# A change to a kernel

A Trainium2 kernel in raw Bass. Each change is traced through the code before it is run; then its result is given, and at the end why.

## The inputs

From the reference program:

~~~python
kernel_name = 'mk_flamingo_gated_d1_seqx_r4_635fb9'
~~~

The reference program's inputs, by name, type and shape:

~~~text
x: float32 [32, 128, 512]
ctx_512: float32 [32, 128, 128]
g_xattn: float32 [1]
g_ffn: float32 [1]
L0_xattn_Wq: float32 [2048, 512]
L0_xattn_w_kc_q: float32 [16, 128, 384]
L0_xattn_w_kc_kv: float32 [16, 128, 128]
L0_xattn_W_qr: float32 [16, 384, 64]
L0_xattn_W_kr: float32 [16, 128, 64]
L0_xattn_Wo: float32 [512, 2048]
L0_ffn_router: float32 [512, 8]
L0_ffn_w_up_gate: float32 [8, 512, 704]
L0_ffn_w_down: float32 [8, 352, 512]
L0_ffn_shared_w_up_gate: float32 [512, 2816]
L0_ffn_shared_w_down: float32 [1408, 512]
~~~

## The kernel

This version passes the check below. Parts that the changes do not touch are left out, as marked.

~~~python
from contextlib import ExitStack
import concourse.bass as bass
from concourse import mybir
F32 = mybir.dt.float32
BF16 = mybir.dt.bfloat16
I32 = mybir.dt.int32
F16 = mybir.dt.float16
ALU = mybir.AluOpType
ACT = mybir.ActivationFunctionType
AX = mybir.AxisListType
P = 128
NB = 32
S = 128
D = 512
KT = D // P
H = 16
R = 64
DQ = 384
NPAIR = H // 2
UPB = 4
NU = NB * UPB
NG = NB // 2
EPS = 1e-5
RSQRT_SEED = float(0x5F3759DF)
RSQRT_OPS = 11
E = 8
I = 352
CAP = 1280
J = 1408
JT = J // P
SLICE = KT * 2 * P + D
PIECE = SLICE // 2
IT = 3
IW = [P, P, I - 2 * P]
XW = KT * 2 * I + IT * D
XPIECE = XW // 4
TPX = CAP // P
NS = E * TPX
IP = IT * P
TOKEN_MID = NB * S // 2
HI, LO = 0, 1
PASSES = ((HI, HI), (HI, LO), (LO, HI))
FIRST_STEP, LOOP_STEP, LOOPS, LAST_STEP = -24, 16, 5, 135
FFN_FIRST = 98
XS_STEP = 118
BODY = 16
def build(nc, x, kv_t, kv_n, gates, Wq, w_qk, W_qr, W_kr, w_kv, Wo_t, router, tables, w_shared, w_expert,
          route_const, token_ids, out):
    ctx = ExitStack()
    with ctx:
        def sem(name):
            return ctx.enter_context(nc.semaphore(name))
        def bank(name):
            return ctx.enter_context(nc.psum_tensor(name, [P, 512], F32))
        ARENA = 53200
        arena = ctx.enter_context(nc.sbuf_tensor("arena", [P, ARENA], F32))
        taken = [0]
        def words(n):
            at = taken[0]
            taken[0] += (n + 7) // 8 * 8
            assert taken[0] <= ARENA, taken[0]
            return arena[:, at:at + n]
        def halves(region):
            return region.bitcast(BF16)
        table_sb = words(4 * P)
        router_sb = words(KT * E).rearrange("p (t e) -> p t e", t=KT)
# ... lines 67 to 115 left out
        x_ln = words(2 * D).rearrange("p (b n) -> p b n", b=2)
        xn1_rows = [halves(words(D)).rearrange("p (l n) -> p l n", l=2) for _ in range(2)]
# ... lines 118 to 123 left out
        def xT2(b):
            region = xT2_region if b < NB - 1 else k_region[:, 5120:5888]
            return halves(region).rearrange("p (l t n) -> p l t n", l=3, t=KT)
# ... lines 127 to 153 left out
        def reuse(n, r=1):
            at = used[r]
            used[r] += n
            assert used[r] <= spare[r].shape[1], (used, spare[r].shape)
            return spare[r][:, at:at + n]
# ... lines 159 to 187 left out
        o_bank = [bank("o0"), bank("o1")]
        p_bank = bank("p_bank")
        m_bank = bank("m_bank")
        ab_bank = [score_bank[0], score_bank[1], o_bank[0], o_bank[1]]
        def piece_bank(q):
            return score_bank[1] if q % 2 == 1 and q < 6 else p_bank
# ... lines 194 to 198 left out
        x1_d = nc.dram_tensor("x1_d", [NB, S, D], F32, kind="Internal").ap()
        xn2_d = nc.dram_tensor("xn2_d", [NB * S, 2 * D], BF16, kind="Internal").ap()
        y_d = nc.dram_tensor("y_d", [8, S, D], F32, kind="Internal").ap()
        xrow_d = nc.dram_tensor("xrow_d", [E * CAP, D], F32, kind="Internal").ap()
# ... lines 203 to 225 left out
        xn1_hi, xn1_lo = sem("xn1_hi"), sem("xn1_lo")
        xT1_in = [sem("xT1_in0"), sem("xT1_in1")]
        lg_mm, lg_up, xn2_hi = sem("lg_mm"), sem("lg_up"), sem("xn2_hi")
# ... lines 229 to 234 left out
        y_in, y_out = sem("y_in"), sem("y_out")
        gu_mm, silu_done, h_mul, h_hi, h_lo = sem("gu_mm"), sem("silu_done"), sem("h_mul"), sem("h_hi"), sem("h_lo")
        acc_mm, y_done, comb_1, comb_2 = sem("acc_mm"), sem("y_done"), sem("comb_1"), sem("comb_2")
        route_step, masked, ranked, rank_up = sem("route_step"), sem("masked"), sem("ranked"), sem("rank_up")
# ... lines 239 to 253 left out
        def wait(eng, s, c, per, it):
            if it is None:
                if c > 0:
                    eng.wait_ge(s, c)
            else:
                assert c > 0
                eng.wait_ge(s, it * per + c)
        def at(c, per, it):
            return c if it is None else it * per + c
        def run_steps(eng, step, last=LAST_STEP):
            for k in range(-12, LOOP_STEP):
                step(k, None)
            with eng.Fori(0, LOOPS) as it:
                for k in range(LOOP_STEP, LOOP_STEP + BODY):
                    step(k, it)
            for k in range(LOOP_STEP + BODY * LOOPS, last + 1):
                step(k, None)
        def within(i, n):
            return 0 <= i < n
        def head_of(hg, h):
            return 8 * (hg // 2) + 2 * h + hg % 2
        def run_shared(eng, step):
            for v in range(22, 33):
                step(v, None)
            with eng.Fori(0, 2) as it:
                for v in range(33, 55):
                    step(v, it)
            for v in range(77, 89):
                step(v, None)
        def run_experts(eng, step, first=0, last=NS + 3):
            for k in range(first, 6):
                step(k, None)
            with eng.Fori(0, 3) as it:
                for k in range(6, 6 + 2 * TPX):
                    step(k, it)
            for k in range(6 + 6 * TPX, last):
                step(k, None)
        def attention_over(eng):
            for s, c in ((o_mm, NB), (x1_done, NB), (lg_mm, NB), (lg_up, NB), (xn2_ready, NB), (xn2_lo, NB),
                         (ropeN_step, 6 * NG)):
                eng.wait_ge(s, c)
            for p in range(2):
                for s in (x1_out, xn2_out):
                    eng.wait_ge(s[p], 16 * NB // 2)
        @block.sync
        def _(sp):
            def step(k, it):
                m = k % 8
                u = k + 3
                if within(u, NU):
                    wait(sp, share_lo, u + 1, 16, it)
                    if it is not None:
                        sp.sem_inc(turn_begun, 1)
                    sp.dma_start_transpose(pT[u % 4].rearrange("p l (h n) -> p (l h) n", h=4),
                                           share[u % 2].rearrange("p l n -> p (l n)")).then_inc(pT_in[u % 4], 16)
                if m == 1:
                    g = (k + 23) // 8
                    if within(g, NG):
                        wait(sp, ropeT_step, 5 * g, 10, it)
                        sp.dma_start(kvT_raw, kv_t[at(g, 2, it)]).then_inc(kvt_in, 16)
# ... lines 314 to 322 left out
                if m == 3:
                    g = k // 8 + 2
                    if within(g, NG):
                        for s in range(2):
                            wait(sp, xn1_lo, 2 * g + s + 1, 4, it)
                            if it is not None:
                                sp.sem_inc(turn_begun, 1)
                            sp.dma_start_transpose(
                                xT1[g % 2].rearrange("p l t n -> p (l t) n")[:, :, s * S:(s + 1) * S],
                                xn1_rows[s].rearrange("p l n -> p (l n)")).then_inc(xT1_in[g % 2], 16)
                if m == 4:
                    g = k // 8 + 3
                    if within(g, NG) and g > 0:
                        wait(sp, xn1_lo, 2 * g, 4, it)
                        sp.dma_start(x_ln, x_g[at(g, 2, it)]).then_inc(xln_in, 16)
                if m == 5:
                    g = k // 8 - 1
# ... lines 340 to 360 left out
            def turn_xn2(b, it):
                if within(b, NB):
                    wait(sp, lg_mm, b if b < NB - 1 else 0, 4, it)
                    if it is not None:
                        sp.sem_inc(turn_begun, 1)
                    sp.dma_start_transpose(xT2(b).rearrange("p l t n -> p (l t) n"),
                                           xn2_rows[b % 2].rearrange("p l n -> p (l n)")).then_inc(xT2_in[b % 2], 16)
# ... lines 368 to 370 left out
            def load_xs(g, it, parts=range(4)):
                for i in parts:
                    sp.dma_start_transpose(xs[g % 2].rearrange("p l t n -> p (l t) n")[:, :, i * S:(i + 1) * S],
                                           xn2_g[at(g, 2, it), i * S:(i + 1) * S]).then_inc(xs_in[g % 2], 16)
            wo_h = Wo_t.rearrange("(h k) n -> h k n", h=H)
            def load_m(h):
                wait(sp, mf_lo, h - 3, 0, None)
                sp.dma_start(mf_ring[:, h % 4, 0:D], wo_h[h]).then_inc(wo_in[h % 4], 16)
                sp.dma_start(mf_ring[:, h % 4, D:], w_kv[h]).then_inc(wo_in[h % 4], 16)
            def load_wsh(n):
                sp.wait_ge(m_mm, H)
                wait(sp, wsh_lo, n - 2, 0, None)
                sp.dma_start(wsh_raw[:, n % 3, :], w_shared[n // 2, :, (n % 2) * PIECE:(n % 2 + 1) * PIECE])\
                    .then_inc(wsh_in[n % 3], 16)
            def load_wx(n, it):
                wait(sp, wx_lo, n - 1, 8, it)
                sp.dma_start(wx_raw[:, n % 2, :], w_x[at(n // 4, 2, it), n % 4]).then_inc(wx_in[n % 2], 16)
# ... lines 388 to 390 left out
            def load_a(c):
                heads = slice(4 * c, 4 * c + 4)
                sp.dma_start(wqk_sb[:, :, heads, :].rearrange("p t h k -> p t (h k)"), w_qk4[c]).then_inc(wa_in[c], 16)
                sp.dma_start(wqr_sb[:, :, heads, :].rearrange("p t h r -> p t (h r)"), W_qr4[c]).then_inc(wa_in[c], 16)
            load_a(0)
            sp.dma_start(x_ln, x_g[0]).then_inc(xln_in, 16)
            load_a(1)
            step(-23, None)
# ... lines 399 to 416 left out
            run_steps(sp, step, XS_STEP - 1)
            sp.wait_ge(scored, NU // 2 - 4)
            sp.wait_ge(pr_mm, 8 * NG)
            for p in range(2):
                sp.wait_ge(xn2_out[p], 16 * 2)
            for k in range(XS_STEP, LAST_STEP + 1):
                step(k, None)
                if k < XS_STEP + 4:
                    load_xs(0, None, [k - XS_STEP])
            sp.wait_ge(ct_mm, NU)
            turn_xn2(NB - 1, None)
            load_wsh(12)
# ... lines 429 to 485 left out
            def shared_step(v, it):
                g, m = v // JT, v % JT
                if v in (28, 32):
                    sp.wait_ge(y_out, 16 * (12 if v == 28 else 16))
                    sp.dma_start(y_sb, y_t[1] if v == 28 else x1_t[2]).then_inc(y_in, 16)
                if 24 <= v < 32:
                    t = v - 24
# ... lines 493 to 504 left out
            def store_out(t, c, it):
                wait(sp, comb_2, c + 1, 8, it)
                sp.dma_start(out[at(t, 8, it)], y_sb[:, t % 4, :]).then_inc(y_out, 16)
# ... lines 508 to 513 left out
        def _(pe):
            def step(k, it):
# ... lines 516 to 544 left out
                if within(u, NU) and u % 2 == 0:
                    g, b, hg = u // 8, u // 4, u % 4
                    wait(pe, exped, u, 16, it)
                    wait(pe, pr_lo, 6 if u == 0 else 8 * g + 2 * hg + 4, 16, it)
                    cols = slice((b % 2) * S, (b % 2 + 1) * S)
                    for i in range(4):
# ... lines 551 to 558 left out
                if within(q, 8 * NG):
                    g, j = q // 8, q % 8
                    wait(pe, pr_lo, q if q >= 6 else q - 1, 16, it)
                    if q in (0, 1):
                        pe.wait_ge(b_lo, 4 + 4 * q)
# ... lines 564 to 587 left out
            def misc(k, it):
                c = k // 8
                if k % 8 in (7, 1):
                    b = 2 * (c - 1) if k % 8 == 7 else 2 * c - 3
                    if within(b, NB - 2):
                        wait(pe, lg_up, b, 4, it)
                        route(b, m_bank, it)
            def route(b, bank, it):
                wait(pe, xT2_in[b % 2], 16 * (b // 2 + 1), 32, it)
                if b == 0:
                    pe.wait_ge(router_split, 5)
                for n in range(3 * KT):
                    mm = pe.matmul(bank[:, 0:3 * E], lhsT=xT2(b)[:, n // KT, n % KT, :],
                                   rhs=router_w[:, n % KT].rearrange("p w e -> p (w e)"),
                                   start=(n == 0), stop=(n == 3 * KT - 1))
                mm.then_inc(lg_mm, 1)
            def fuse_m(h):
                pe.wait_ge(mf_lo, h + 1)
                if h < 2:
                    pe.wait_ge(b_lo, 5 + h)
                else:
                    pe.wait_ge(m_lo, h - 1)
                for n, (a, w) in enumerate(PASSES):
                    mm = pe.matmul(o_bank[h % 2][:, :], lhsT=mf_w[:, h % 4, a, D:], rhs=mf_w[:, h % 4, w, 0:D],
                                   start=(n == 0), stop=(n == 2))
                mm.then_inc(m_mm, 1)
# ... lines 614 to 639 left out
            pe.wait_ge(const_in, 64)
            def gate_up(v, it, parts=(0, 1)):
                g, m = v // JT, v % JT
                wait(pe, h_mul, v - 1, 22, it)
                if m == 0:
                    wait(pe, xs_in[g % 2], 64 * (g // 2 + 1), 64, it)
                if g == 0:
                    pe.wait_ge(wsh_lo, 2 * (m + 1))
                for c in parts:
                    dst = (gate_bank, up_bank)[c][v % 2]
                    for n in range(3 * KT):
                        t, (a, w) = n // 3, PASSES[n % 3]
                        col = t * 2 * P + c * P
                        mm = pe.matmul(dst[:, :], lhsT=wsh[m][:, a, col:col + P], rhs=xs[g % 2][:, w, t, :],
                                       start=(n == 0), stop=(n == 3 * KT - 1))
                if 1 in parts:
                    mm.then_inc(gu_mm, 1)
            def down(v, it):
                g, m = v // JT, v % JT
                wait(pe, h_lo, v + 1, 22, it)
                for t in range(4):
                    if m == 0 and v > 0:
                        wait(pe, y_done, 4 * g - 3 + t, 8, it)
                    for n, (a, w) in enumerate(PASSES):
                        mm = pe.matmul(acc_bank[t][:, :], lhsT=hsh[v % 2][:, a, t * P:(t + 1) * P],
                                       rhs=wsh[m][:, w, KT * 2 * P:], start=(m == 0 and n == 0),
                                       stop=(m == JT - 1 and n == 2))
                    if v == 8 * JT - 1:
                        mm.then_inc(acc_mm, 1)
                if m == JT - 1 and v < 8 * JT - 1:
                    mm.then_inc(acc_mm, 1)
            for k in range(-12, NU - 1):
                step(k, None)
            gate_up(0, None)
            step(NU - 1, None)
            for k in range(NU, LAST_STEP + 1):
                step(k, None)
            pe.wait_ge(lg_up, NB - 2)
            gate_up(1, None)
            gate_up(2, None, (0,))
            pe.wait_ge(x1_done, NB)
            for b in (NB - 2, NB - 1):
                route(b, o_bank[b % 2], None)
            pe.wait_ge(lg_up, NB)
            down(0, None)
            for v in range(22):
                if v == 4:
                    pe.wait_ge(masked, 1)
                    pe.wait_ge(h_mul, 3)
                    pe.matmul(gate_bank[0][:, 0:N8], lhsT=route_sb[:, 0:P], rhs=mask32, start=True, stop=True)
                    pe.matmul(gate_bank[0][:, N8:2 * N8], lhsT=route_sb[:, P:2 * P], rhs=mask32,
                              start=True, stop=True).then_inc(ranked, 1)
                    down(3, None)
                    pe.wait_ge(rank_up, 1)
                if v == 14:
                    pe.wait_ge(h_mul, 13)
                    pe.wait_ge(onehots, 8)
                    for n in range(2 * NB):
                        mm = pe.matmul(gate_bank[0][:, 0:NS], lhsT=low_is[:, n // NB, n % NB, :],
                                       rhs=high_is[:, n // NB, n % NB, :], start=(n == 0), stop=(n == 2 * NB - 1))
                    mm.then_inc(slots_mm, 1)
                    down(13, None)
                    pe.wait_ge(slots_up, 1)
                if v == 2:
                    gate_up(2, None, (1,))
                if v > 2:
                    gate_up(v, None)
                if v not in (0, 1, 4, 14):
                    down(v - 1, None)
            down(21, None)
            pe.wait_ge(h_mul, 22)
            pe.wait_ge(y_done, 8)
            def expert_step(k, it):
                if within(k, NS):
                    expert_gate_up(k, it)
                if within(k - 2, NS):
                    expert_down(k - 2, it)
            def expert_gate_up(i, it):
                e = i // TPX
                if i % TPX == 0:
# ... lines 720 to 729 left out
            def expert_down(i, it):
                e = i // TPX
                wait(pe, hxT_in[i % 4], 16 * (i // 4 + 1), 80, it)
                wait(pe, xo_up, i - 1, 20, it)
                for j in range(IT):
                    for n, (a, w) in enumerate(PASSES):
                        col = KT * 2 * I + j * D
                        mm = pe.matmul(xd_bank[i % 2][:, :], lhsT=hxT[i % 4][0:IW[j], a, j, :],
                                       rhs=wx[e % 2][0:IW[j], w, col:col + D], start=(j == 0 and n == 0),
                                       stop=(j == IT - 1 and n == 2))
                mm.then_inc(xd_mm, 1)
            run_experts(pe, expert_step, 0, NS)
            pe.wait_ge(xmul, NS - 1)
            gate_up(22, None)
            for k in range(NS, NS + 2):
                expert_step(k, None)
            pe.wait_ge(xmul, NS)
            pe.wait_ge(xo_up, NS)
            def shared_step(v):
                if v < 88:
                    gate_up(v, None)
                down(v - 1, None)
            for v in range(23, 89):
                shared_step(v)
        @block.scalar
        def _(act):
            def step(k, it):
                m = k % 8
                u = k + 4
                if within(u, NU):
                    wait(act, normed, u + 1, 16, it)
                    wait(act, pT_in[(u - 2) % 4], 16 * ((u - 2) // 4 + 1), 64, it)
                    act.copy(share[u % 2][:, HI, :], prob[:, u % 4].rearrange("p h n -> p (h n)"))\
                        .then_inc(share_hi, 1)
                c = k // 8
                if m in (5, 6):
                    b = 2 * (c - 1) + m - 5
                    if within(b, NB):
                        wait(act, xn2_rest, b + 1, 4, it)
                        act.copy(xn2_rows[b % 2][:, 1, :], xn2[:, b % 2, :]).then_inc(xn2_mid, 1)
                if m in (4, 5):
                    b = 2 * (c - 1) + m - 4
                    if within(b, NB):
                        wait(act, xn2_ready, b + 1, 4, it)
                        wait(act, xn2_out[b % 2], 16 * (b // 2), 32, it)
                        wait(act, xT2_in[b % 2], 16 * (b // 2), 32, it)
                        act.copy(xn2_rows[b % 2][:, HI, :], xn2[:, b % 2, :]).then_inc(xn2_hi, 1)
                if m == 2 and within(c + 2, NG):
                    g = c + 2
                    wait(act, xT1_in[(g - 1) % 2], 32 * ((g - 1) // 2 + 1), 32, it)
                    for s in range(2):
                        wait(act, xn1_ready, 2 * g + s + 1, 4, it)
                        act.copy(xn1_rows[s][:, HI, :], x_ln[:, s, :]).then_inc(xn1_hi, 1)
                if k % 2 == 1:
                    exps(k + 6, it)
                u = k + 2
                if within(u, NU):
                    wait(act, ct_mm, u + 1, 16, it)
                    act.copy(cT[u % 2][:, HI].rearrange("p h n -> p (h n)"), ctx_bank[u % 2][:, :]).then_inc(ct_hi, 1)
                if k % 2 == 0:
                    exps(k + 6, it)
                upper_piece(k + 12, it)
                if -12 <= k < -4:
                    for h in (2 * (k + 12), 2 * (k + 12) + 1):
                        act.wait_ge(m_mm, h + 1)
                        act.copy(M_w[:, HI, h, :], o_bank[h % 2][:, :]).then_inc(m_hi, 1)
                    for h in (2 * (k + 12) + 4, 2 * (k + 12) + 5):
                        if h < H:
                            upper_mf(h)
                if it is None and (k - FFN_FIRST) % 2 == 0 and within((k - FFN_FIRST) // 2, 12):
                    split_wsh((k - FFN_FIRST) // 2)
            def exps(u, it):
                if within(u, NU):
                    wait(act, maxed, u + 1, 16, it)
                    for h in range(4):
                        mm = act.activation(prob[:, u % 4, h, :], score_bank[u % 2][:, h * S:(h + 1) * S], ACT.Exp,
                                            bias=neg_max[:, u % 4, h:h + 1], accum_out=den[:, u % 4, h:h + 1])
                    mm.then_inc(exped, 1)
            def upper_mf(h):
                act.wait_ge(wo_in[h % 4], 32 * (h // 4 + 1))
                wait(act, m_mm, h - 3, 0, None)
                act.copy(mf_w[:, h % 4, HI, :], mf_ring[:, h % 4, :]).then_inc(mf_hi, 1)
            def upper_piece(q, it):
                if within(q, 8 * NG):
                    wait(act, pr_mm, q + 1, 16, it)
                    g, j = q // 8, q % 8
                    jp = slice(2 * (j // 2), 2 * (j // 2) + 2)
                    dst = (qT, kT)[j % 2][g % 2]
                    if q == 9:
                        act.wait_ge(b_mm, 4)
                    act.copy(dst[:, HI, jp, :],
                             piece_bank(q)[:, :].rearrange("p (m n) -> p m n", m=2)).then_inc(pr_hi, 1)
            def split_wsh(n):
                act.wait_ge(wsh_in[n % 3], 16 * (n // 3 + 1))
                act.copy(wsh[n // 2][:, HI, (n % 2) * PIECE:(n % 2 + 1) * PIECE], wsh_raw[:, n % 3, :])\
                    .then_inc(wsh_hi, 1)
            def split_wx(n, it):
                e, r = n // 4, n % 4
                wait(act, wx_in[n % 2], 16 * (n // 2 + 1), 64, it)
                if r == 0:
                    wait(act, xd_mm, TPX * (e - 1), 2 * TPX, it)
                act.copy(wx[e % 2][:, HI, r * XPIECE:(r + 1) * XPIECE], wx_raw[:, n % 2, :]).then_inc(wx_hi, 1)
            def upper_a(half):
                act.wait_ge(a_mm, half + 1)
                act.copy(A_w[:, HI, 8 * half:8 * half + 8, :].rearrange("p h r -> p (h r)"),
                         ab_bank[half][:, :]).then_inc(a_hi, 1)
            def upper_wq(h):
                if h % 4 == 0:
                    act.wait_ge(wq_in[h // 4], 16)
                act.copy(Wq_w[h // 8][:, HI, h % 8, :], Wq_sb[:, h, :]).then_inc(wq_hi, 1)
            def upper_b(n):
                act.wait_ge(b_mm, n + 1)
                act.copy(B_w[:, HI, n % KT, (n // KT) * 512:(n // KT + 1) * 512],
                         ab_bank[(n + 2) % 4][:, :]).then_inc(b_hi, 1)
# ... lines 844 to 852 left out
                upper_b(n)
            for h in range(4):
                upper_mf(h)
            act.wait_ge(kr_in, 16)
            act.copy(Kr_w[:, HI, :], kr_stage).then_inc(kr_hi, 1)
            act.wait_ge(const_in, 64)
            act.activation(tanh_sb, gate_sb, ACT.Tanh).then_inc(tanh_done, 1)
            for n in range(4, 8):
                upper_b(n)
            def silu_step(v, it):
                wait(act, gu_mm, v + 1, 22, it)
                act.activation(silu[v % 2], gate_bank[v % 2][:, :], ACT.Silu).then_inc(silu_done, 1)
            run_steps(act, step)
            silu_step(0, None)
            silu_step(1, None)
            attention_over(act)
            for v in range(1, 22):
                if v == 4:
                    act.wait_ge(ranked, 1)
                    act.copy(rt_rank, gate_bank[0][:, 0:N8])
                    act.copy(rt_count, gate_bank[0][:, N8:2 * N8]).then_inc(rank_up, 1)
                if v > 1:
                    silu_step(v, None)
                if v < 6:
                    split_wsh(10 + 2 * v)
                    split_wsh(11 + 2 * v)
                if v == 3:
                    act.wait_ge(gap_done, 1)
# ... lines 881 to 885 left out
            def expert_step(k, it):
                e = (k - 2) // TPX + 1
                if k >= 2 and e < E and (k - 2) % TPX in (0, 2, 4, 6):
                    split_wx(4 * e + (k - 2) % TPX // 2, it)
                if within(k, NS):
                    wait(act, xgate_mm, k + 1, 20, it)
                    act.activation(silu[k % 2][:, 0:I], gate_bank[k % 2][:, 0:I], ACT.Silu).then_inc(xsilu, 1)
                i = k - 2
                if within(i, NS):
                    wait(act, xd_mm, i + 1, 20, it)
                    wait(act, xo_out[i % 4], 16 * (i // 4), 80, it)
                    act.copy(xo[:, i % 4, :], xd_bank[i % 2][:, :]).then_inc(xo_up, 1)
# ... lines 898 to 901 left out
            def shared_step(v, it):
                if 22 < v < 88:
                    silu_step(v, it)
            run_shared(act, shared_step)
        @block.vector
        def _(dve):
            def lower(dst, src, hi):
                return dve.tensor_tensor(dst, src, hi, ALU.subtract)
            def step(k, it):
# ... lines 911 to 913 left out
                def links(*which):
                    if m in (0, 1) and (within(g2, NG) or within(g1, NG)):
                        for i in which:
                            rsqrt_link(i, g2, g1, it)
                if m == 0:
                    if within(g2, NG):
                        wait(dve, stat2, 2 * g2 + 2, 4, it)
                    if within(g1, NG):
                        wait(dve, stat1, 2 * g1 + 2, 4, it)
                u = k + 5
                if within(u, NU):
                    wait(dve, exped, u + 1, 16, it)
                    dve.reciprocal(rden[:, u % 4, :], den[:, u % 4, :]).then_inc(inverted, 1)
                links(*((1,) if m == 0 else ()))
                if k % 2 == 1:
                    row_max(k + 6, it)
                u = k + 4
                if within(u, NU):
                    wait(dve, share_hi, u + 1, 16, it)
                    lower(share[u % 2][:, LO, :], prob[:, u % 4].rearrange("p h n -> p (h n)"),
                          share[u % 2][:, HI, :]).then_inc(share_lo, 1)
                if k % 4 == 3 and within(k // 4, NB):
# ... lines 936 to 938 left out
                    if b == 0:
                        dve.wait_ge(tanh_done, 1)
                    dve.scalar_tensor_tensor(out=x1[b % 4], in0=o_bank[b % 2][:, :], scalar=tanh_sb[:, 0:1],
                                             in1=x1[b % 4], op0=ALU.mult, op1=ALU.add).then_inc(x1_done, 1)
                u = k + 2
                if within(u, NU):
                    wait(dve, ct_hi, u + 1, 16, it)
                    lower(cT[u % 2][:, LO].rearrange("p h n -> p (h n)"), ctx_bank[u % 2][:, :],
                          cT[u % 2][:, HI].rearrange("p h n -> p (h n)")).then_inc(ct_lo, 1)
                links(*((2, 3) if m == 0 else (6,)))
                if k % 2 == 0:
                    row_max(k + 6, it)
                if m == 2 and within(c + 2, NG):
                    for s in range(2):
                        wait(dve, xn1_hi, 2 * (c + 2) + s + 1, 4, it)
                        lower(xn1_rows[s][:, LO, :], x_ln[:, s, :], xn1_rows[s][:, HI, :]).then_inc(xn1_lo, 1)
                if m == 4:
                    norm_2(1, g2, g1, it)
                q = k + 12
                if within(q, 8 * NG):
                    wait(dve, pr_hi, q + 1, 16, it)
                    g, j = q // 8, q % 8
                    jp = slice(2 * (j // 2), 2 * (j // 2) + 2)
                    dst = (qT, kT)[j % 2][g % 2]
                    lower(dst[:, LO, jp, :], piece_bank(q)[:, :].rearrange("p (m n) -> p m n", m=2),
                          dst[:, HI, jp, :]).then_inc(pr_lo, 1)
                links(*((4, 5) if m == 0 else (7, 8, 9, 10, 11)))
                if m == 1:
                    norm_1(g1, it)
                if m == 3:
                    norm_2(0, g2, g1, it)
                if -12 <= k < -4:
                    for h in (2 * (k + 12), 2 * (k + 12) + 1):
                        dve.wait_ge(m_hi, h + 1)
                        lower(M_w[:, LO, h, :], o_bank[h % 2][:, :], M_w[:, HI, h, :]).then_inc(m_lo, 1)
                if m in (0, 2):
                    b = 2 * c - 4 if m == 0 else 2 * c - 3
                    if within(b, NB - 2):
                        logits_of(b, m_bank, it)
                if k % 4 == 3 and within(k // 4, NB):
                    b = k // 4
                    wait(dve, x1_done, b + 1, 4, it)
                    dve.bn_stats(stats[:, b % 2, :], x1[b % 4]).then_inc(stat2, 1)
                if m == 6 and within(c + 3, NG):
                    g = c + 3
                    wait(dve, xln_in, 16 * (g + 1), 32, it)
                    for s in range(2):
                        dve.bn_stats(stats[:, 2 + s, :], x_ln[:, s, :]).then_inc(stat1, 1)
            def logits_of(b, bank, it):
                wait(dve, lg_mm, b + 1, 4, it)
                parts = bank[:, 0:3 * E].rearrange("p (w e) -> p e w", w=3)
                dve.tensor_reduce(logits[:, b, :] if it is None else logits[:, bass.ds(at(b, 4, it), 1), :],
                                  parts if it is None else parts.unsqueeze(1), AX.X, ALU.add).then_inc(lg_up, 1)
            def row_max(u, it):
                if within(u, NU):
                    wait(dve, scored, u // 2 + 1, 8, it)
                    dve.tensor_reduce(neg_max[:, u % 4, :], score_bank[u % 2][:, :].rearrange("p (h n) -> p h n", h=4),
                                      AX.X, ALU.max, negate=True).then_inc(maxed, 1)
            def rsqrt_link(i, g2, g1, it):
                has2, has1 = within(g2, NG), within(g1, NG)
                cols = slice(0 if has2 else 2, 4 if has1 else 2)
                v, y, n = var_eps[:, cols], rstd[:, cols], newton[:, cols]
                if i == 1:
                    for j in range(cols.start, cols.stop):
                        ins = dve.bn_aggr(mean_var[:, j, :], stats[:, j, :])
                    ins.then_inc(rsqrt_step, 1)
                    return
                wait(dve, rsqrt_step, RSQRT_OPS * g1 + i - 1, 2 * RSQRT_OPS, it)
                if i == 2:
# ... lines 1008 to 1022 left out
                elif i == 10:
                    ins = dve.scalar_tensor_tensor(out=n, in0=n, scalar=-0.5 * 0.375 ** 3, in1=y,
                                                   op0=ALU.mult, op1=ALU.mult)
                else:
                    ins = dve.scalar_tensor_tensor(out=y, in0=n, scalar=1.5 * 0.375, in1=y,
                                                   op0=ALU.add, op1=ALU.mult)
                ins.then_inc(rsqrt_step, 1)
            def norm_1(g1, it):
                if within(g1, NG):
                    wait(dve, rsqrt_step, RSQRT_OPS * (g1 + 1), 2 * RSQRT_OPS, it)
                    for s in range(2):
                        dve.tensor_scalar(x_ln[:, s, :], x_ln[:, s, :], mean_var[:, 2 + s, 0:1],
                                          rstd[:, 2 + s:3 + s], ALU.subtract, ALU.mult).then_inc(xn1_ready, 1)
            def norm_2(s, g2, g1, it):
                if within(g2, NG):
                    b = 2 * g2 + s
                    wait(dve, rsqrt_step, RSQRT_OPS * (g1 + 1), 2 * RSQRT_OPS, it)
                    wait(dve, xn2_lo, b - 1, 4, it)
                    dve.tensor_scalar(xn2[:, s, :], x1[b % 4], mean_var[:, s, 0:1], rstd[:, s:s + 1],
                                      ALU.subtract, ALU.mult).then_inc(xn2_ready, 1)
            def lower_a(half):
                dve.wait_ge(a_hi, half + 1)
                lower(A_w[:, LO, 8 * half:8 * half + 8, :].rearrange("p h r -> p (h r)"), ab_bank[half][:, :],
                      A_w[:, HI, 8 * half:8 * half + 8, :].rearrange("p h r -> p (h r)")).then_inc(a_lo, 1)
            def lower_wq(h):
                dve.wait_ge(wq_hi, h + 1)
                lower(Wq_w[h // 8][:, LO, h % 8, :], Wq_sb[:, h, :], Wq_w[h // 8][:, HI, h % 8, :])\
                    .then_inc(wq_lo[0], 1)
            def lower_b(n):
                dve.wait_ge(b_hi, n + 1)
                cols = slice((n // KT) * 512, (n // KT + 1) * 512)
                lower(B_w[:, LO, n % KT, cols], ab_bank[(n + 2) % 4][:, :], B_w[:, HI, n % KT, cols]).then_inc(b_lo, 1)
            for k in range(FIRST_STEP, -14):
                step(k, None)
# ... lines 1057 to 1065 left out
            dve.wait_ge(kr_hi, 1)
            lower(Kr_w[:, LO, :], kr_stage, Kr_w[:, HI, :]).then_inc(kr_lo, 1)
            for n in range(4, 8):
                lower_b(n)
# ... lines 1070 to 1079 left out
            def hidden(v, it):
                wait(dve, silu_done, v + 1, 22, it)
                dve.tensor_tensor(h32[v % 2], silu[v % 2], up_bank[v % 2][:, :], ALU.mult).then_inc(h_mul, 1)
                wait(dve, h_mul, v + 1, 22, it)
                dve.tensor_copy(hsh[v % 2][:, HI, :], h32[v % 2]).then_inc(h_hi, 1)
                wait(dve, h_hi, v + 1, 22, it)
                lower(hsh[v % 2][:, LO, :], h32[v % 2], hsh[v % 2][:, HI, :]).then_inc(h_lo, 1)
            def add_shared(g, it):
                if g < 7:
                    wait(dve, acc_mm, g + 1, 2, it)
                wait(dve, y_in, 16 * (g + 1 if it is None and g < 2 else g + 3), 32, it)
                for t in range(4):
                    if g == 7:
                        dve.wait_ge(comb_2, 28 + t + 1)
                        dve.wait_ge(acc_mm, 8 + t)
                    dve.scalar_tensor_tensor(out=y_sb[:, t, :], in0=acc_bank[t][:, :], scalar=tanh_sb[:, 1:2],
                                             in1=y_sb[:, t, :], op0=ALU.mult, op1=ALU.add).then_inc(y_done, 1)
# ... lines 1097 to 1110 left out
            def link(ins):
                links[0] += 1
                ins.then_inc(route_step, 1)
                dve.wait_ge(route_step, links[0])
            def tiles(v):
                return v.unsqueeze(2).broadcast_to([P, NB, E])
            def per(v):
                return v.rearrange("p (b e) -> p b e", e=E)
# ... lines 1119 to 1166 left out
            def low_hot(r):
                c, rows = r // 2, slice(r % 2 * 16, r % 2 * 16 + 16)
                dve.tensor_tensor(low_is[:, c, rows, :], ramp_up[:, 0:P].unsqueeze(1).broadcast_to([P, 16, P]),
                                  slot_low[:, c, rows].unsqueeze(2).broadcast_to([P, 16, P]),
                                  ALU.is_equal).then_inc(onehots, 1)
            def high_hot(r):
                c, rows = r // 2, slice(r % 2 * 16, r % 2 * 16 + 16)
                link(dve.tensor_tensor(high_is[:, c, rows, :],
                                       ramp_up[:, 0:NS].unsqueeze(1).broadcast_to([P, 16, NS]),
                                       slot_high[:, c, rows].unsqueeze(2).broadcast_to([P, 16, NS]), ALU.is_equal))
                dve.tensor_tensor(high_is[:, c, rows, :], high_is[:, c, rows, :],
                                  token_sb[:, rows].unsqueeze(2).broadcast_to([P, 16, NS]),
                                  ALU.mult).then_inc(onehots, 1)
            ramp_up = route_sb[:, 2 * P + E:]
            hidden(0, None)
            hidden(1, None)
            for b in (NB - 2, NB - 1):
                logits_of(b, o_bank[b % 2], None)
            def lower_wsh(n):
                dve.wait_ge(wsh_hi, n + 1)
                cols = slice((n % 2) * PIECE, (n % 2 + 1) * PIECE)
                lower(wsh[n // 2][:, LO, cols], wsh_raw[:, n % 3, :], wsh[n // 2][:, HI, cols]).then_inc(wsh_lo, 1)
            attention_over(dve)
            choose()
            lower_wsh(12)
            lower_wsh(13)
            for v in range(2, 22):
                hidden(v, None)
                if v < 6:
                    lower_wsh(10 + 2 * v)
# ... lines 1197 to 1214 left out
            def expert_step(k, it):
                if within(k, NS):
                    wait(dve, xsilu, k + 1, 20, it)
                    wait(dve, xup_mm, k + 1, 20, it)
                    dve.tensor_tensor(h32[k % 2][:, 0:I], silu[k % 2][:, 0:I], up_bank[k % 2][:, 0:I],
                                      ALU.mult).then_inc(xmul, 1)
                    wait(dve, xmul, k + 1, 20, it)
                    wait(dve, hxT_in[(k - 2) % 4], 16 * ((k - 2) // 4 + 1), 80, it)
                    dve.tensor_copy(h_rows[k % 2][:, HI, 0:I], h32[k % 2][:, 0:I]).then_inc(xhh, 1)
                    wait(dve, xhh, k + 1, 20, it)
                    lower(h_rows[k % 2][:, LO, 0:I], h32[k % 2][:, 0:I], h_rows[k % 2][:, HI, 0:I]).then_inc(xhl, 1)
            for i in range(2):
                dve.memset(h_rows[i][:, :, I:IP], 0.0).then_inc(pad_zero, 1)
            dve.wait_ge(pad_zero, 2)
            run_experts(dve, expert_step)
            def shared_step(v, it):
                g, m = v // JT, v % JT
                if v < 88:
                    hidden(v, it)
                if m == 0 and g > 2:
                    add_shared(g - 1, it)
                if v >= 84 and v < 88:
                    add_experts(28 + v - 84, None)
                if 24 <= v < 32:
                    add_experts(v - 24, None)
                if v >= 34 and 1 <= m <= 4:
                    add_experts(4 * (g - 1) + m - 1, it)
            run_shared(dve, shared_step)
        @block.gpsimd
        def _(pool):
            tab = table_sb.rearrange("p (i n) -> p i n", i=4)
            def both(t):
                return tab[:, t, :].unsqueeze(1).broadcast_to([P, 2, P])
            def step(k, it):
                m = k % 8
                c = k // 8
                if -12 <= k < -6:
                    lower_mf(2 * (k + 12) + 4)
                    lower_mf(2 * (k + 12) + 5)
                u = k + 5
                if within(u, NU):
                    wait(pool, inverted, u + 1, 16, it)
                    pool.tensor_tensor(prob[:, u % 4], prob[:, u % 4],
                                       rden[:, u % 4, :].unsqueeze(2).broadcast_to([P, 4, S]),
                                       ALU.mult).then_inc(normed, 1)
                if m in (5, 6):
                    b = 2 * (c - 1) + m - 5
                    if within(b, NB):
                        wait(pool, xn2_mid, b + 1, 4, it)
                        pool.tensor_tensor(xn2_rows[b % 2][:, 2, :], xn2[:, b % 2, :], xn2_rows[b % 2][:, 1, :],
                                           ALU.subtract).then_inc(xn2_lo, 1)
                if m in (4, 5):
                    b = 2 * (c - 1) + m - 4
                    if within(b, NB):
                        wait(pool, xn2_hi, b + 1, 4, it)
                        pool.tensor_tensor(xn2[:, b % 2, :], xn2[:, b % 2, :], xn2_rows[b % 2][:, HI, :],
                                           ALU.subtract).then_inc(xn2_rest, 1)
                if m == 0 and within(c + 2, NG):
                    g = c + 2
                    raw = kvT_raw.rearrange("p r (b n) -> p r b n", b=2)
                    a, b = (r.rearrange("p (b n) -> p b n", b=2) for r in (rope_a, rope_b))
                    base = 5 * g
                    def link(ins, i):
                        ins.then_inc(ropeT_step, 1)
                        wait(pool, ropeT_step, base + i, 10, it)
                    wait(pool, kvt_in, 16 * (g + 1), 32, it)
                    wait(pool, pr_mm, 8 * (g - 1), 16, it)
                    wait(pool, ropeN_step, max(6 * (g - 3) + 6, 0), 12, it)
                    link(pool.tensor_tensor(a, raw[:, 0], both(0), ALU.mult), 1)
                    link(pool.tensor_tensor(b, raw[:, 1], both(1), ALU.mult), 2)
                    link(pool.tensor_tensor(kvT[g % 2][:, HI, :], rope_a, rope_b, ALU.add), 3)
                    link(pool.tensor_tensor(a, a, b, ALU.add), 4)
                    link(pool.tensor_tensor(kvT[g % 2][:, LO, :], rope_a, kvT[g % 2][:, HI, :], ALU.subtract), 5)
                if m == 1 and within((k + 7) // 8, NG):
                    g = (k + 7) // 8
                    a, b = (r.rearrange("p (b n) -> p b n", b=2) for r in (rope_a, rope_b))
                    base = 6 * g
                    def link(ins, i):
                        ins.then_inc(ropeN_step, 1)
                        wait(pool, ropeN_step, base + i, 12, it)
                    wait(pool, kvn_in, 16 * (g + 1), 32, it)
                    wait(pool, ct_mm, 8 * (g - 1), 16, it)
                    hf = P // 2
                    link(pool.tensor_tensor(a, kvN_raw, both(2), ALU.mult), 1)
                    link(pool.tensor_tensor(b[:, :, 0:hf], kvN_raw[:, :, hf:P],
                                            tab[:, 3, 0:hf].unsqueeze(1).broadcast_to([P, 2, hf]), ALU.mult), 2)
                    link(pool.tensor_tensor(b[:, :, hf:P], kvN_raw[:, :, 0:hf],
                                            tab[:, 3, hf:P].unsqueeze(1).broadcast_to([P, 2, hf]), ALU.mult), 3)
                    link(pool.tensor_tensor(kvN[g % 2][:, HI], a, b, ALU.add), 4)
                    link(pool.tensor_tensor(a, a, b, ALU.add), 5)
                    link(pool.tensor_tensor(kvN[g % 2][:, LO], a, kvN[g % 2][:, HI], ALU.subtract), 6)
                if it is None and (k - FFN_FIRST) % 2 == 0 and within((k - FFN_FIRST) // 2, 12):
                    lower_wsh((k - FFN_FIRST) // 2)
            def lower_mf(h):
                pool.wait_ge(mf_hi, h + 1)
                pool.tensor_tensor(mf_w[:, h % 4, LO, :], mf_ring[:, h % 4, :], mf_w[:, h % 4, HI, :],
                                   ALU.subtract).then_inc(mf_lo, 1)
            def lower_wsh(n):
                pool.wait_ge(wsh_hi, n + 1)
                cols = slice((n % 2) * PIECE, (n % 2 + 1) * PIECE)
                pool.tensor_tensor(wsh[n // 2][:, LO, cols], wsh_raw[:, n % 3, :], wsh[n // 2][:, HI, cols],
                                   ALU.subtract).then_inc(wsh_lo, 1)
            pool.memset(one, 1.0).then_inc(zeroed, 1)
# ... lines 1318 to 1321 left out
            for h in range(1, H, 2):
                pool.wait_ge(wq_hi, h + 1)
                pool.tensor_tensor(Wq_w[h // 8][:, LO, h % 8, :], Wq_sb[:, h, :], Wq_w[h // 8][:, HI, h % 8, :],
                                   ALU.subtract).then_inc(wq_lo[1], 1)
            for h in range(4):
# ... lines 1327 to 1329 left out
            def wait_first(s, c, per, it, i):
                wait(pool, s, c, per, it)
                if it is not None:
                    pool.tensor_tensor(waited[:, i:i + 1], one, one, ALU.add)
            attention_over(pool)
            def lower_wx(n, it):
                e, cols = n // 4, slice((n % 4) * XPIECE, (n % 4 + 1) * XPIECE)
                wait(pool, wx_hi, n + 1, 8, it)
                pool.tensor_tensor(wx[e % 2][:, LO, cols], wx_raw[:, n % 2, :], wx[e % 2][:, HI, cols],
                                   ALU.subtract).then_inc(wx_lo, 1)
            pool.wait_ge(routed, 2)
            pool.wait_ge(slots_up, 1)
            def gather(i, it):
                e = i // TPX
                wait_first(xgT_in[i % 4], 16 * (i // 4), 80, it, i % (2 * TPX))
                if i % TPX == 0:
                    cols = at(TPX * e, 2 * TPX, it)
                    pool.tensor_copy(ids[:, e % 2, :], slot_tokens[:, cols:cols + TPX] if it is None else
                                     slot_tokens[:, bass.ds(cols, TPX)]).then_inc(ids_now, 1)
                    wait_first(ids_now, e + 1, 2, it, 2 * TPX + e % 2)
                pool.indirect_dma_start(
                    out=xg[i % 4], out_offset=None, in_=xn2_d,
                    in_offset=bass.IndirectOffsetOnAxis(ap=ids[:, e % 2, i % TPX:i % TPX + 1], axis=0))\
                    .then_inc(xg_in[i % 4], 16)
            def expert_step(k, it):
                e = (k - 2) // TPX + 1
                if k >= 2 and e < E and (k - 2) % TPX in (0, 2, 4, 6):
                    lower_wx(4 * e + (k - 2) % TPX // 2, it)
                if within(k + 4, NS):
                    gather(k + 4, it)
# ... lines 1360 to 1364 left out
            def gather_rows(s, it):
                wait_first(comb_2, 4 * s, 8, it, 2 * TPX + 2 + s % 2)
                cols = at(4 * s, 8, it)
                src = lambda v: (v[:, cols:cols + 4, :] if it is None else v[:, bass.ds(cols, 4), :])
                pool.tensor_copy(weight_now.rearrange("p (b c) -> p b c", c=2), src(weight_of))
                pool.tensor_copy(slot_now.rearrange("p (b c) -> p b c", c=2), src(slot_of)).then_inc(now_done, 1)
                wait_first(now_done, s + 1, 2, it, 2 * TPX + 4 + s % 2)
                for i in range(8):
                    pool.indirect_dma_start(out=r_sb[:, i, :], out_offset=None, in_=xrow_d,
                                            in_offset=bass.IndirectOffsetOnAxis(ap=slot_now[:, i:i + 1], axis=0))\
                        .then_inc(r_in, 16)
            def shared_step(v, it):
                g, m = v // JT, v % JT
                if v in (22, 28):
                    gather_rows(0 if v == 22 else 1, None)
                if v == 32:
                    gather_rows(2, None)
                if v >= 34 and m == 5 and g < 8:
                    gather_rows(g, it)
# ... lines 1384 to 1387 left out
def kernel(**inputs):
# ... lines 1389 to 1427 left out
    args = [nc.dram_tensor(k, a.shape, mybir.dt.from_np(a.dtype), kind="ExternalInput").ap()
            for k, a in arrays.items()]
    out = nc.dram_tensor("result", (NB, S, D), F32, kind="ExternalOutput").ap()
# ... lines 1431 to 1434 left out
~~~

## The check

Each version is built for the chip and then run in the instruction-level simulator with its race detector on. The run must end, and the outputs must be finite and agree with the reference within bounds. A version can fail by a data race, a semaphore race, a deadlock, NaN or inf, wrong values, a read of memory that it has not written, or a refusal by the build. The simulator fills memory that was never written with NaN and refuses most reads of bytes that still belong to an earlier tile.

## Change 1, to the kernel above

~~~diff
--- before.py
+++ after.py
@@ -42,7 +42,7 @@
 PASSES = ((HI, HI), (HI, LO), (LO, HI))
 FIRST_STEP, LOOP_STEP, LOOPS, LAST_STEP = -24, 16, 5, 135
 FFN_FIRST = 98
-XS_STEP = 118
+XS_STEP = 121
 BODY = 16
 def build(nc, x, kv_t, kv_n, gates, Wq, w_qk, W_qr, W_kr, w_kv, Wo_t, router, tables, w_shared, w_expert,
           route_const, token_ids, out):
@@ -270,6 +270,8 @@
                 step(k, None)
         def within(i, n):
             return 0 <= i < n
+        def last_route(b):
+            return p_bank[:, (b % 2) * P:]
         def head_of(hg, h):
             return 8 * (hg // 2) + 2 * h + hg % 2
         def run_shared(eng, step):
@@ -678,10 +680,13 @@
             gate_up(1, None)
             gate_up(2, None, (0,))
             pe.wait_ge(x1_done, NB)
+            down(0, None)
+            gate_up(2, None, (1,))
+            pe.wait_ge(silu_done, 2)
             for b in (NB - 2, NB - 1):
-                route(b, o_bank[b % 2], None)
+                route(b, last_route(b), None)
+            down(1, None)
             pe.wait_ge(lg_up, NB)
-            down(0, None)
             for v in range(22):
                 if v == 4:
                     pe.wait_ge(masked, 1)
@@ -700,11 +705,9 @@
                     mm.then_inc(slots_mm, 1)
                     down(13, None)
                     pe.wait_ge(slots_up, 1)
-                if v == 2:
-                    gate_up(2, None, (1,))
                 if v > 2:
                     gate_up(v, None)
-                if v not in (0, 1, 4, 14):
+                if v not in (0, 1, 2, 4, 14):
                     down(v - 1, None)
             down(21, None)
             pe.wait_ge(h_mul, 22)
@@ -786,9 +789,12 @@
                 if within(u, NU):
                     wait(act, ct_mm, u + 1, 16, it)
                     act.copy(cT[u % 2][:, HI].rearrange("p h n -> p (h n)"), ctx_bank[u % 2][:, :]).then_inc(ct_hi, 1)
+                if m == 2:
+                    upper_piece(k + 12, it)
                 if k % 2 == 0:
                     exps(k + 6, it)
-                upper_piece(k + 12, it)
+                if m != 2:
+                    upper_piece(k + 12, it)
                 if -12 <= k < -4:
                     for h in (2 * (k + 12), 2 * (k + 12) + 1):
                         act.wait_ge(m_mm, h + 1)
@@ -862,9 +868,13 @@
             def silu_step(v, it):
                 wait(act, gu_mm, v + 1, 22, it)
                 act.activation(silu[v % 2], gate_bank[v % 2][:, :], ACT.Silu).then_inc(silu_done, 1)
-            run_steps(act, step)
+            run_steps(act, step, NU)
             silu_step(0, None)
+            for k in range(NU + 1, LAST_STEP - 1):
+                step(k, None)
             silu_step(1, None)
+            for k in range(LAST_STEP - 1, LAST_STEP + 1):
+                step(k, None)
             attention_over(act)
             for v in range(1, 22):
                 if v == 4:
@@ -948,10 +958,6 @@
                 links(*((2, 3) if m == 0 else (6,)))
                 if k % 2 == 0:
                     row_max(k + 6, it)
-                if m == 2 and within(c + 2, NG):
-                    for s in range(2):
-                        wait(dve, xn1_hi, 2 * (c + 2) + s + 1, 4, it)
-                        lower(xn1_rows[s][:, LO, :], x_ln[:, s, :], xn1_rows[s][:, HI, :]).then_inc(xn1_lo, 1)
                 if m == 4:
                     norm_2(1, g2, g1, it)
                 q = k + 12
@@ -962,6 +968,10 @@
                     dst = (qT, kT)[j % 2][g % 2]
                     lower(dst[:, LO, jp, :], piece_bank(q)[:, :].rearrange("p (m n) -> p m n", m=2),
                           dst[:, HI, jp, :]).then_inc(pr_lo, 1)
+                if m == 2 and within(c + 2, NG):
+                    for s in range(2):
+                        wait(dve, xn1_hi, 2 * (c + 2) + s + 1, 4, it)
+                        lower(xn1_rows[s][:, LO, :], x_ln[:, s, :], xn1_rows[s][:, HI, :]).then_inc(xn1_lo, 1)
                 links(*((4, 5) if m == 0 else (7, 8, 9, 10, 11)))
                 if m == 1:
                     norm_1(g1, it)
@@ -1181,7 +1191,7 @@
             hidden(0, None)
             hidden(1, None)
             for b in (NB - 2, NB - 1):
-                logits_of(b, o_bank[b % 2], None)
+                logits_of(b, last_route(b), None)
             def lower_wsh(n):
                 dve.wait_ge(wsh_hi, n + 1)
                 cols = slice((n % 2) * PIECE, (n % 2 + 1) * PIECE)
@@ -1285,8 +1295,8 @@
                     link(pool.tensor_tensor(kvT[g % 2][:, HI, :], rope_a, rope_b, ALU.add), 3)
                     link(pool.tensor_tensor(a, a, b, ALU.add), 4)
                     link(pool.tensor_tensor(kvT[g % 2][:, LO, :], rope_a, kvT[g % 2][:, HI, :], ALU.subtract), 5)
-                if m == 1 and within((k + 7) // 8, NG):
-                    g = (k + 7) // 8
+                if m == 3 and within((k + 5) // 8, NG):
+                    g = (k + 5) // 8
                     a, b = (r.rearrange("p (b n) -> p b n", b=2) for r in (rope_a, rope_b))
                     base = 6 * g
                     def link(ins, i):
~~~

### Trace

1. Hunks in order.
- `XS_STEP` 118 to 121: SP issues the four `load_xs(0, ...)` parts at k = 121..124.
- New `last_route(b)`: `p_bank` from column (b%2)*128.
- PE tail: `down(0)`, the up half of `gate_up(2)`, a wait `silu_done >= 2`, routes 30 and 31 into `last_route`, `down(1)`, then `lg_up >= 32`. The v loop drops that up half and `down(1)`.
- ACT: at m == 2 `upper_piece(k+12)` precedes `exps(k+6)`.
- ACT: `silu_step(0)` after step 128, `silu_step(1)` after step 133.
- DVE: the `xn1_lo` lowering at m == 2 follows `pr_lo`.
- DVE: `logits_of` 30 and 31 read `last_route`.
- Pool: rope of `kvN` moves from m == 1 to m == 3.

2. Does the later `XS_STEP` starve PE? PE steps through 126, then `gate_up(0)` waits `xs_in[0] >= 64`. The last part is issued after SP `step(124)`, which needs `share_lo >= 128`. That comes from DVE step 123, fed by ACT step 123, Pool step 122 and `exps(127)` at ACT step 121. ACT step 123 needs `pT_in` for unit 125, issued at SP step 122. None of the printed links is a PE step after 126.

3. Could SP block earlier in `turn_xn2`? PE routes b = 28 only at k = 127, so turning b = 29 (`lg_mm >= 29`) must follow the loads. Its rows exist only after Pool step 126, and those for b = 28 after Pool step 125. Turn b = 27 needs `lg_mm >= 27`, met by route 26 at k = 119. The exact SP step is left out; the producers place b = 29 after 124 if each turn follows its row producer in step order.

4. ACT reorder, k = 2: `upper_piece(14)` waits `pr_mm >= 15`, then `exps(8)`. PE piece 14 needs `pr_lo >= 14`, from DVE step 1. Score 10 waits `exped >= 10`, which needs ACT step 3, already behind piece 14 in the old order. At k = -6, piece 6 uses `p_bank` and `exps(0)` reads `score_bank[0]`. At k = 122, q = 134 is out of range. Nothing printed on the path to a piece needs the displaced unit's exponential.

5. DVE reorder, k = 2: `pr_lo(14)` waits for ACT's `pr_hi >= 15`; the `xn1` rows there are group 2, whose pieces are q = 16..23. Piece 14 belongs to group 1. SP's transpose at m == 3 and the `x_ln` reload at m == 4 still wait on `xn1_lo`, so no cycle or early overwrite appears.

6. Pool rope: old k = 1 gives (1+7)//8 = 1; new k = 3 gives (3+5)//8 = 1. Group 0 is at -5. Loop k = 19 and 27 give groups 3 and 4, with `per` 12 for two groups. The last is k = 115, group 15; k = 123 gives 16 and is skipped. `ropeT` at k = 8c needs N groups through c-1, and group c ran at 8c-5. For k = 11, `ct_mm >= 8` needs unit 7 only. PE's context lines and the `kvN_raw` load lie in gaps; the visible counts remain consistent.

7. ACT tail: `silu_step(0)` needs `gu_mm >= 1`, issued before PE step 127. `silu_step(1)` needs `gate_up(1)`, which waits `lg_up >= 30`; logits 29 are at DVE step 130 and route 29 at PE step 129. ACT steps 134 and 135 are not needed for that. The address of `silu` is left out, so an overlap with a late attention buffer cannot be judged.

8. PE tail counts. `down(0)` waits `h_lo >= 1`, and DVE runs `hidden(0)` before the last logits. It follows `x1_done >= 32`, so the old `o_bank` reads are over. The up half of unit 2 waits `h_mul >= 1` and raises `gu_mm` to 3. `down(1)` waits `h_lo >= 2` from `hidden(1)`, which precedes the logits on DVE. In the loop v = 3 gives `gate_up(3)`, `down(2)`, and v = 4 gives `down(3)`. No unit is lost or repeated, and there is no wait cycle.

9. Is `p_bank` free? The banks assigned to `gate_bank`, `up_bank` and `acc_bank` are left out. The `silu_done >= 2` wait fits `p_bank` being `gate_bank[1]`; `gate_up(3)` comes after `lg_up >= 32`. That mapping stays an inference, and the next point does not need it.

10. Do routes 30 and 31 conflict with their readers? `last_route(30)` is columns 0 onward and `last_route(31)` columns 128 onward of the one 2 KiB `p_bank`. Route 30 ends with `mm.then_inc(lg_mm, 1)`, count 31. DVE then passes `wait(dve, lg_mm, b + 1, ...)` and reads columns 0..23. PE goes straight to route 31 and writes columns 128..151 on the same 128 partitions.

11. Is anything between them? Route 31 waits only `xT2_in[1] >= 256`. `turn_xn2(31)` waits `lg_mm` 0, meaning nothing, and its rows come from `xn2_hi`, `xn2_mid` and `xn2_lo`, all made before the last logits. `lg_up >= 32` comes after both routes. In `misc` each route has `wait(pe, lg_up, b, ...)` before reusing `m_bank`; here the old code had two separate `o_bank` banks in place of that wait. DVE being inside `hidden(1)` when route 30 ends may delay its read, but orders nothing.

12. Do disjoint columns help? Route 31's `start=True` clears bits, not data, so logits 30 survive in value. The Trainium skill's PSUM page states that a TensorE write and a VectorE read in one bank and quadrant collide even at disjoint columns, without arbitration. So the pair is a PSUM bank conflict with no semaphore between.

13. Ranking: the unordered DVE read of `p_bank` for b = 30 against PE's write for b = 31 is the only fault followed to its end. Whether the accesses overlap in time depends on the schedule, but their lack of order is certain. The hidden `silu` placement remains a lesser doubt. The forecast is a data race on the bank, with no earlier hang in the printed chains.

Verdict before the run: it fails with a data race (chance of passing: 24 in 100).

### Result

The version failed with a data race.

~~~text
PsumBankConflict: PSUM bank conflict (core 0): DVE READ(p_bank) and the earlier PE WRITE(p_bank) both use PSUM bank 6, partitions 0-31, and nothing orders them: the earlier instruction is PE instruction #6132 and engine DVE is only synchronized with PE instructions through #6120.
Prior Instruction I-8571 :  PE Matmult out=[dt.float32@p_bank_set+128:[[512, 128], [1, 24]]] in=[dt.bfloat16@arena_set+1160:[[106400, 128], [1, 24]], dt.bfloat16@arena_set+39680:[[106400, 128], [1, 128]]] start_tensor_calc=False stop_tensor_calc=True tile_size=(128, 128) tile_position=(0, 0)  update:S[lg_mm]++1
Current Instruction I-16605 : DVE TensorReduce wait:S[lg_mm]>=31 out=[dt.float32@arena_set+1392:[[53200, 128], [1, 8]]] in=[dt.float32@p_bank_set:[[512, 128], [1, 8], [8, 3]]] op=AluOpType.add axis=AxisListType.X  update:S[lg_up]++1
~~~

## Trying a fix

Steps 10 and 11 found it: the `Matmult` at `p_bank_set+128` is route 31's last, PE #6132, twelve after #6120, route 30's last. The `TensorReduce` waiting `lg_mm>=31` reads logits 30. Route 31 needs the `lg_up` wait that `misc` has.

~~~diff
--- before.py
+++ after.py
@@ -685,4 +685,5 @@
             pe.wait_ge(silu_done, 2)
             for b in (NB - 2, NB - 1):
+                pe.wait_ge(lg_up, b)
                 route(b, last_route(b), None)
             down(1, None)
~~~

Route 31 now waits `lg_up >= 31`, raised by the DVE read of logits 30. That read needs only `lg_mm >= 31` and `hidden(0)` and `hidden(1)`, whose inputs PE issued before, so no cycle appears. Route 30 repeats a met wait of 30. The final wait of 32 still guards logits 31. The remaining risk is a second fault in the unprinted placement of `silu`, the gate banks or the later `xs` loads. Chance of passing: 80 in 100.

The patched version passed the check.

The run confirms that the message's pair is now ordered and that no other fault stops the check; the patched version was not run on a chip. The patch cures the fault and keeps the whole change. It gives up the overlap of route 31 with the read of logits 30. No other printed place needs mending. The forecast's "needs only" omits the DVE work queued earlier, partly left out. No run tested each hunk alone.

## Why change 1 failed

The rule is in the message and in the Trainium skill's PSUM page: two engines must not meet in one bank and quadrant, disjoint columns included. Before the change, `o_bank[b % 2]` gave the last two results different banks, so the missing wait between the routes did no harm.

A chip could be harmed too: that page says overlapping accesses raise `PSUM_COLLISION` and mostly give the reader wrong data.

The trace in hindsight. The forecast was right. Steps 10 to 12 decided it, and the message names exactly the pair they describe.

Step 9 inferred the `gate_bank` mapping, and steps 3, 6 and 7 touched left-out lines. The doubt of step 7 over `silu` placement is settled for the checker, since the patched version keeps that order. The same pass supports the reorderings of steps 4 to 6, but says nothing about the chip.

To carry over. When results that had separate PSUM banks are packed into disjoint columns of one bank on the same quadrant of partitions, check that each reader waits for the last PE write to that bank and quadrant, or that PE waits for the reader before its next write there. A count reached by the reader's own producer is not enough.
